# A change to a kernel

A Trainium2 kernel in raw Bass. Each change is traced through the code before it is run; then its result is given, and at the end why.

## The inputs

The reference program's inputs, by name, type and shape:

~~~text
L0_attn_x: float32 [8, 512, 128]
L0_attn_w_qkv: float32 [128, 384]
L0_attn_w_out: float32 [128, 128]
L0_attn_b_out: float32 [128]
L0_ffn_router_w: float32 [8, 128]
L0_ffn_w_gate: float32 [8, 128, 256]
L0_ffn_w_up: float32 [8, 128, 256]
L0_ffn_w_down: float32 [8, 256, 128]
L1_attn_W: float32 [128, 384]
L1_attn_b: float32 [384]
L1_ffn_U1: float32 [128, 32]
L1_ffn_V1: float32 [32, 512]
L1_ffn_b1: float32 [512]
L1_ffn_U2: float32 [512, 32]
L1_ffn_V2: float32 [32, 128]
L1_ffn_b2: float32 [128]
~~~

## The kernel

This version passes the check below. Parts that the changes do not touch are left out, as marked.

~~~python
from contextlib import ExitStack
import concourse.bass as bass
from concourse import mybir
F32 = mybir.dt.float32
F32R = mybir.dt.float32r
I32 = mybir.dt.int32
U32 = mybir.dt.uint32
ALU = mybir.AluOpType
ACT = mybir.ActivationFunctionType
AX_X = mybir.AxisListType.X
P = 128
B, T, D = 8, 512, 128
NT = T // P
EPS = 1e-5
class Norm:
    def __init__(self, nc, ctx, name, src, const, xt_ps, x=None):
        self.nc, self.src, self.const, self.xt_ps = nc, src, const, xt_ps
        sb = lambda n, s, d=F32: ctx.enter_context(nc.sbuf_tensor(f"{name}_{n}", s, d))
        sem = lambda n: ctx.enter_context(nc.semaphore(f"{name}_{n}"))
# ... lines 20 to 31 left out
        self.xn_done = [sem(f"xn_done{k}") for k in range(2)]
        self.xt_done = [sem(f"xt_done{k}") for k in range(2)]
    def load(self, sp, at, x_free):
        u, pair, par = at.u, at.pair, at.par
# ... lines 36 to 41 left out
        nc, u, pair, par = self.nc, at.u, at.pair, at.par
# ... lines 43 to 51 left out
    def root(self, pool, at):
        nc, u, pair, par = self.nc, at.u, at.pair, at.par
        pool.wait_ge(self.var_done, u + 1)
        nc.gpsimd.tensor_tensor(self.var[par][:], self.mv[par][:, :, 1], self.const["eps"][:, 0:NT],
                                ALU.add).then_inc(self.eps_added, 1)
# ... lines 57 to 59 left out
    def normalise(self, dve, at):
        nc, u, pair, par = self.nc, at.u, at.pair, at.par
# ... lines 62 to 67 left out
        last.then_inc(self.xn_done[par], 1)
    def transpose(self, pe, at):
        nc, u, pair, par = self.nc, at.u, at.pair, at.par
        pe.wait_ge(self.xn_done[par], pair + 1)
# ... lines 72 to 75 left out
class Unit:
    def __init__(self, pair, par, n, ways=2):
        self.pair, self.par, self.n, self.ways, self.u = pair, par, n, ways, pair * ways + par
    def after(self, k):
        pair, par = self.pair + (self.par + k) // self.ways, (self.par + k) % self.ways
        if isinstance(pair, int) and not 0 <= pair < self.n // self.ways:
            return None
        return Unit(pair, par, self.n, self.ways)
def skewed(engine, iteration, lead, lag=0, n=B, ways=2):
# ... lines 85 to 87 left out
    with engine.Fori(first, last) as pair:
# ... lines 89 to 102 left out
def make_constants(nc, ctx):
    sb = lambda n, s, d=F32: ctx.enter_context(nc.sbuf_tensor(n, s, d))
    const = dict(eps=sb("eps", [P, 8]), minus_half=sb("minus_half", [P, 8]), ident=sb("ident", [P, P]))
    zeroed = ctx.enter_context(nc.semaphore("ident_zeroed"))
    with nc.Block() as block:
        @block.gpsimd
        def _(pool):
            nc.gpsimd.memset(const["eps"][:], EPS)
            nc.gpsimd.memset(const["minus_half"][:], -0.5)
            nc.gpsimd.memset(const["ident"][:], 0.0).then_inc(zeroed, 1)
            pool.wait_ge(zeroed, 1)
# ... lines 114 to 119 left out
def make_ffn_weights(nc, ctx, U1, V1, b1, U2, V2, b2):
    sb = lambda n, s, d=F32: ctx.enter_context(nc.sbuf_tensor(f"ffn_{n}", s, d))
    w = dict(u1=sb("u1", [P, 4, R]), v1=sb("v1", [P, FF]), v1_hi=sb("v1_hi", [P, FF], F32R),
             v1_stack=sb("v1_stack", [P, FF], F32R), b1=sb("b1", [P, FC]), u2=sb("u2", [P, FC, R]),
             v2=sb("v2", [P, D]), v2_half=sb("v2_half", [P, D]), b2=sb("b2", [P, D]),
             b2_half=sb("b2_half", [P, D]))
    loaded = ctx.enter_context(nc.semaphore("ffn_weights_loaded"))
    split = ctx.enter_context(nc.semaphore("ffn_v1_split"))
    def load(pool):
# ... lines 129 to 137 left out
        nc.gpsimd.tensor_scalar_mul(w["v2_half"][:], w["v2"][:], 0.5).then_inc(split, 1)
        pool.wait_ge(split, 1)
        nc.gpsimd.tensor_scalar_mul(w["b2_half"][:], w["b2"][:], 0.5).then_inc(split, 1)
        pool.wait_ge(split, 2)
        nc.gpsimd.tensor_copy(w["v1_hi"][:], w["v1"][:]).then_inc(split, 1)
        pool.wait_ge(split, 3)
        for g in range(4):
# ... lines 145 to 150 left out
            last.then_inc(split, 1)
            pool.wait_ge(split, 4 + g)
    return w, load
def ffn_stage(nc, name, src, dst, const, w, routed=None):
    with ExitStack() as ctx:
        sb = lambda n, s, d=F32: ctx.enter_context(nc.sbuf_tensor(f"{name}_{n}", s, d))
        ps = lambda n, s: ctx.enter_context(nc.psum_tensor(f"{name}_{n}", s, F32))
        sem = lambda n: ctx.enter_context(nc.semaphore(f"{name}_{n}"))
        xt_ps = ps("xt_ps", [P, T])
        norm = Combined(nc, ctx, name, src, const, xt_ps, *routed) if routed else \
            Norm(nc, ctx, name, src, const, xt_ps)
        xt = [sb(f"xt{k}", [P, T]) for k in range(2)]
        xb = [sb(f"xb{k}", [P, NT, D]) for k in range(2)]
        rank = [sb(f"rank{k}", [P, T], F32R) for k in range(2)]
        hid = [sb(f"hid{c}", [P, T]) for c in range(FC)]
        low = [sb(f"low{k}", [P, T]) for k in range(2)]
# ... lines 167 to 169 left out
        low_ps = ps("low_ps", [P, T])
        out_ps = [ps(f"out_ps{k}", [P, NT, D]) for k in range(2)]
        xt_copied, rank_done, rank_hi, rank_lo = [sem(n) for n in ("xt_copied", "rank_done", "rank_hi", "rank_lo")]
        hid_done, gelu_done, low_done, low_copied = [sem(n) for n in ("hid_done", "gelu_done", "low_done", "low_copied")]
        out_done = sem("out_done")
        xb_done = [sem(f"xb_done{k}") for k in range(2)]
# ... lines 176 to 181 stand in the diff
                def iteration(t):
                    if at := t.after(3):
                        if routed:
                            norm.load(sp, at)
                        else:
                            norm.load(sp, at, xb_done)
                    if at := t.after(0):
                        sp.wait_ge(y_done[at.par], at.pair + 1)
                        sp.dma_start(dst_v[at.u], y[at.par][:]).then_inc(y_stored[at.par], 16)
                skewed(sp, iteration, lead=3)
                for par in range(2):
                    sp.wait_ge(y_stored[par], 16 * (B // 2))
            @block.gpsimd
            def _(pool):
                def iteration(t):
                    if routed and (at := t.after(3)):
# ... lines 198 to 208 stand in the diff
                def iteration(t):
                    if at := t.after(0):
                        pe.wait_ge(rank_lo, at.u + 1)
                        for c in range(FC):
                            pe.wait_ge(gelu_done, at.u * FC + max(c - 1, 0))
                            nc.tensor.matmul(hid_ps[c % 2][:], w["v1_stack"][:, c * P:(c + 1) * P],
# ... lines 215 to 219 left out
                    if at := t.after(0):
# ... lines 221 to 226 left out
                        pe.wait_ge(y_done[at.par], at.pair)
                        for i in range(NT):
                            last = nc.tensor.matmul(out_ps[at.par][:, i, :], low[at.par][:, i * P:(i + 1) * P],
# ... lines 230 to 235 left out
            def _(act):
                def iteration(t):
# ... lines 238 to 245 left out
                    if at := t.after(1):
                        act.wait_ge(rank_done, at.u + 1)
                        nc.scalar.copy(rank[at.par][:], rank_ps[:]).then_inc(rank_hi, 1)
                    if at := t.after(0):
                        act.wait_ge(low_done, at.u + 1)
                        nc.scalar.copy(low[at.par][:], low_ps[:]).then_inc(low_copied, 1)
                    if at := t.after(2):
                        act.wait_ge(norm.xt_done[at.par], at.pair + 1)
                        nc.scalar.copy(xt[at.par][:], xt_ps[:]).then_inc(xt_copied, 1)
                skewed(act, iteration, lead=2)
            @block.vector
            def _(dve):
                def iteration(t):
                    if at := t.after(2):
                        if routed:
                            norm.combine(dve, at, xb_done, 1)
                        norm.statistics(dve, at)
                    if at := t.after(1):
                        dve.wait_ge(rank_hi, at.u + 1)
                        nc.vector.tensor_tensor(rank[at.par][64:P, :], rank_ps[64:P, :],
                                                rank[at.par][64:P, :].bitcast(F32),
                                                ALU.subtract).then_inc(rank_lo, 1)
                    if routed and (at := t.after(4)):
# ... lines 269 to 274 stand in the diff
                        dve.wait_ge(y_stored[at.par], 16 * at.pair)
                        nc.vector.tensor_tensor(y[at.par][:], out_ps[at.par][:], xb[at.par][:],
                                                ALU.add).then_inc(y_done[at.par], 1)
                skewed(dve, iteration, lead=4 if routed else 2)
MASKED = -9000000000000000.0
def make_causal_weights(nc, ctx, W, bias):
    sb = lambda n, s, d=F32: ctx.enter_context(nc.sbuf_tensor(f"causal_{n}", s, d))
    w = dict(w=sb("w", [P, 3 * D]), bias=sb("bias", [P, 3]), bq=sb("bq", [P, 1]), bv=sb("bv", [P, D]),
             mask=sb("mask", [P, P]))
    loaded = ctx.enter_context(nc.semaphore("causal_weights_loaded"))
    made = ctx.enter_context(nc.semaphore("causal_constants_made"))
    def load(pool):
# ... lines 287 to 299 left out
def causal_stage(nc, name, src, dst, const, w):
    SCALE = float(D) ** -0.5
    with ExitStack() as ctx:
        sb = lambda n, s, d=F32: ctx.enter_context(nc.sbuf_tensor(f"{name}_{n}", s, d))
        ps = lambda n, s: ctx.enter_context(nc.psum_tensor(f"{name}_{n}", s, F32))
        sem = lambda n: ctx.enter_context(nc.semaphore(f"{name}_{n}"))
        xt_ps = ps("xt_ps", [P, T])
        norm = Norm(nc, ctx, name, src, const, xt_ps)
# ... lines 308 to 322 left out
        (xt_copied, q_done, k_done, v_done, q_copied, k_copied, v_copied, res_done, score_done, mask_added,
         max_done, exp_done, prob_t_done, prob_t_copied, value_done, inv_done) = [
            sem(n) for n in ("xt_copied", "q_done", "k_done", "v_done", "q_copied", "k_copied", "v_copied",
                             "res_done", "score_done", "mask_added", "max_done", "exp_done", "prob_t_done",
                             "prob_t_copied", "value_done", "inv_done")]
        copying = sem("copying")
        res_copied = [sem(f"res_copied{k}") for k in range(2)]
        y_done = [sem(f"y_done{k}") for k in range(2)]
        y_stored = [sem(f"y_stored{k}") for k in range(2)]
        dst_v = dst.rearrange("b (i p) d -> b p i d", p=P)
        with nc.Block() as block:
            @block.sync
            def _(sp):
                def iteration(t):
                    if at := t.after(3):
                        norm.load(sp, at, res_copied)
                    if at := t.after(0):
                        sp.wait_ge(y_done[at.par], at.pair + 1)
# ... lines 341 to 345 left out
            def _(pool):
                def iteration(t):
                    if at := t.after(2):
                        norm.root(pool, at)
                        pool.wait_ge(norm.xn_done[at.par], at.pair + 1)
                        pool.wait_ge(y_done[at.par], at.pair)
# ... lines 352 to 355 left out
            def _(pe):
# ... lines 357 to 374 left out
                def iteration(t):
# ... lines 376 to 400 left out
                    if now:
# ... lines 402 to 404 left out
                        pe.wait_ge(y_done[1 - now.par], now.pair + now.par)
# ... lines 406 to 415 left out
            def _(act):
# ... lines 417 to 423 left out
                def iteration(t):
# ... lines 425 to 432 left out
                    if now:
                        exponential(now, 2)
                        exponential(now, 3)
                        for i in (0, 1, 2, 3):
                            act.wait_ge(prob_t_done, now.u * NT + i + 1)
                            act.wait_ge(value_done, now.u * NT + max(i - 1, 0))
                            nc.scalar.copy(prob_t[i % 2][:, 0:i + 1, :],
                                           prob_t_ps[i % 2][:, 0:i + 1, :]).then_inc(prob_t_copied, 1)
                    if ahead := t.after(2):
                        act.wait_ge(norm.xt_done[ahead.par], ahead.pair + 1)
                        nc.scalar.copy(xt[ahead.par][:], xt_ps[:]).then_inc(xt_copied, 1)
                skewed(act, iteration, lead=2)
            @block.vector
            def _(dve):
                def row_max(at, i):
                    n = (i + 1) * P
                    dve.wait_ge(score_done, at.u * NT + i + 1)
                    nc.vector.tensor_tensor(score_ps[i % 2][:, i * P:n], score_ps[i % 2][:, i * P:n],
                                            w["mask"][:], ALU.add).then_inc(mask_added, 1)
# ... lines 452 to 454 left out
                def iteration(t):
# ... lines 456 to 463 left out
                    if nxt:
                        dve.wait_ge(k_done, nxt.u + 1)
                        nc.vector.tensor_scalar(k_[nxt.par][:], k_ps[:], w["bias"][:, 1:2], None,
                                                ALU.add).then_inc(k_copied, 1)
                    if now:
                        row_max(now, 3)
                    if nxt:
                        dve.wait_ge(v_done, nxt.u + 1)
                        nc.vector.tensor_tensor(v[nxt.par][:], qv_ps[:].rearrange("p (i d) -> p i d", i=NT),
                                                w["bv"][:].unsqueeze(1).to_broadcast([P, NT, D]),
                                                ALU.add).then_inc(v_copied, 1)
                    if ahead:
                        norm.normalise(dve, ahead)
                    if now:
                        dve.wait_ge(exp_done, (now.u + 1) * NT)
                        nc.vector.reciprocal(inv_sum[now.par][:], row_sum[now.par][:]).then_inc(inv_done, 1)
                        dve.wait_ge(inv_done, now.u + 1)
# ... lines 481 to 483 left out
                        for i in range(NT):
                            last = nc.vector.scalar_tensor_tensor(
                                y[now.par][:, i, :], out_ps[:, i, :], inv_sum[now.par][:, i:i + 1],
                                res[now.par][:, i, :], ALU.mult, ALU.add)
                        last.then_inc(y_done[now.par], 1)
                skewed(dve, iteration, lead=2)
H = 16
DH = D // H
SLOTS = H // 2
PARTS = 4
MAX_ROW = PARTS * DH
KROWS = 64
HALF = SLOTS // 2
# ... lines 497 to 503 stand in the diff
        pool.dma_start(w["qk"][:], wqk).then_inc(loaded, 16)
        for n in range(2):
            rot = w["rot"][:, n, :].rearrange("p (a e c) -> p a e c", e=2, c=DH // 2 * SLOTS)
            plain = wqk[:, n, :].rearrange("p (a e c) -> p a e c", e=2, c=DH // 2 * SLOTS)
            for e in range(2):
                pool.dma_start(rot[:, :, e, :], plain[:, :, 1 - e, :]).then_inc(loaded, 16)
        pool.dma_start(w["v"][:], wv).then_inc(loaded, 16)
        pool.dma_start(w["o"][:], wo).then_inc(loaded, 16)
        pool.dma_start(w["bo"][:], bo.partition_broadcast(P)).then_inc(loaded, 16)
        pool.dma_start(w["cos"][:], cos).then_inc(loaded, 16)
        pool.dma_start(w["sin"][:], sin).then_inc(loaded, 16)
        nc.gpsimd.memset(w["k_rest"][:], 0.0).then_inc(zeroed, 1)
        for low in range(2):
# ... lines 517 to 522 stand in the diff
    def __init__(self, nc, ctx, name, const, xt_ps, x, given):
        super().__init__(nc, ctx, name, None, const, xt_ps, x)
        self.given = given
    def wait_for_x(self, dve, at):
        dve.wait_ge(self.given[at.par], at.pair + 1)
def heads_stage(nc, name, src, whole_src, dst, const, w, r, slots, w_route, r_next, slots_next):
# ... lines 529 to 534 left out
    TAKE, STATISTICS, NORMALISE = 1, 49, 58
    ROUTE_STATISTICS, ROUTE_NORMALISE, ROUTE_XT, LOGITS, COUNT, EXPONENT = 48, 53, 56, 60, 24, 5
    with ExitStack() as ctx:
        sb = lambda n, s, d=F32: ctx.enter_context(nc.sbuf_tensor(f"{name}_{n}", s, d))
        ps = lambda n, s: ctx.enter_context(nc.psum_tensor(f"{name}_{n}", s, F32))
        sem = lambda n: ctx.enter_context(nc.semaphore(f"{name}_{n}"))
        misc_ps = ps("misc_ps", [P, T])
        norm = Combined(nc, ctx, name, src, const, misc_ps, r, slots)
# ... lines 543 to 547 left out
        qx = [sb(f"qx{k}", [P, SLOTS, T], F32R) for k in range(2)]
        kx = [sb(f"kx{k}", [P, SLOTS, T], F32R) for k in range(2)]
        vx = [sb(f"vx{k}", [P, NT, H, 32]) for k in range(2)]
# ... lines 551 to 554 left out
        inv_sum = sb("inv_sum", [P, NT, H])
        o = [sb(f"o{i}", [P, H, DH]) for i in range(NT)]
        oT = sb("oT", [P, T])
        y = [sb(f"y{k}", [P, NT, D]) for k in range(2)]
        max_ps = [ps(f"max_ps{k}", [P, 2, T]) for k in range(2)]
        score_ps = [ps(f"score_ps{k}", [P, T]) for k in range(2)]
# ... lines 561 to 570 stand in the diff
        y_done = [sem(f"y_done{k}") for k in range(2)]
        y_stored = [sem(f"y_stored{k}") for k in range(2)]
        expanded = [[sem(f"expanded{k}{half}") for half in range(2)] for k in range(2)]
        m_placed = [[sem(f"m_placed{k}{half}") for half in range(2)] for k in range(2)]
        kept = [sem(f"kept{k}") for k in range(2)]
        y_norm = Kept(nc, ctx, f"{name}_y_norm", const, misc_ps, y, y_done)
# ... lines 577 to 583 left out
        spilled = nc.dram_tensor(f"{name}_spilled", [2, 2, 2, 3, DH, SLOTS, T], F32).ap()
# ... lines 585 to 593 left out
        with nc.Block() as block:
            @block.sync
            def _(sp):
                def place_max(at, half):
# ... lines 598 to 601 left out
                    for par in range(2):
                        row = 64 * par + MAX_ROW
                        sp.dma_start(qx[at.par][row:row + 1, half * HALF:(half + 1) * HALF, :].bitcast(F32),
                                     max_spilled[at.par, half, par].rearrange("s i q -> s (i q)").unsqueeze(0)
                                     ).then_inc(m_placed[at.par][half], 16)
                def spill(at):
                    for n in range(2):
                        sp.wait_ge(lo_done, at.u * 2 + n + 1)
                        for half in range(2):
                            sp.wait_ge(expanded[at.par][half], EXPANDS * at.pair)
                        for part, source in enumerate((hi[n], lo[n], hi[n])[:2 + n]):
# ... lines 613 to 620 stand in the diff
                            for pair in range(2):
                                to = 64 * par + 2 * DH * pair
                                start = pair if n else 0
                                sp.dma_start(wide[at.par][to:to + 2 * DH, slots, :].bitcast(F32),
                                             spilled[at.par, n, par, start:start + 2, :, slots, :]
                                             .rearrange("l d s t -> (l d) s t")).then_inc(expanded[at.par][half], 16)
                    sp.wait_ge(k_filled, 1)
                    for par in range(2):
                        row = 64 * par + MAX_ROW
                        sp.dma_start(qx[at.par][row:row + 1, slots, :].bitcast(F32),
                                     kx[0][MAX_ROW + 1:MAX_ROW + 2, 0:HALF, :].bitcast(F32)).then_inc(expanded[at.par][half], 16)
                def iteration(t):
                    if at := t.after(4):
                        norm.load(sp, at)
                    if at := t.after(0):
                        sp.wait_ge(y_done[at.par], at.pair)
# ... lines 637 to 647 left out
                    if at := t.after(-1):
                        sp.wait_ge(y_done[at.par], at.pair + 1)
# ... lines 650 to 661 left out
            def _(pool):
                def iteration(t):
                    if at := t.after(0):
                        pool.wait_ge(res_loaded[at.par], 16 * (at.pair + 1))
                        nc.gpsimd.tensor_tensor(res[at.par][:], res[at.par][:],
                                                w["bo"][:].unsqueeze(1).to_broadcast([P, NT, D]),
                                                ALU.add).then_inc(res_done[at.par], 1)
                    if at := t.after(2):
                        for n in range(2):
                            pool.wait_ge(sin_done, at.u * 2 + n + 1)
                            pool.wait_ge(lo_done, at.u * 2 + n)
                            nc.gpsimd.tensor_tensor(rotated[:], by_cos[:], by_sin[:], ALU.add).then_inc(rope_done, 1)
# ... lines 674 to 686 left out
            def _(pe):
                def values(at, s):
# ... lines 689 to 694 left out
                    for j in range(4):
                        last = nc.tensor.matmul(value_ps[32 * j:32 * j + 32, :], vx[at.par][:, c, 4 * g + j, :],
                                                prob[4 * (s % 2) + j][:], start=(c == 0), stop=(c == NT - 1))
                    last.then_inc(set_done[s % 2], 1)
                def score(at, k):
                    head, c = 4 * (k // 16) + k % 4, k // 4 % NT
                    places = score_places(at)
                    pe.wait_ge(exp_done, at.u * STEPS + max(k - len(places) + 1, 0))
                    if k % (STEPS // 2) == 0:
                        pe.wait_ge(m_placed[at.par][k // (STEPS // 2)], 32 * (at.pair + 1))
                    nc.tensor.matmul(places[k % len(places)], rows(kx[at.par], head)[:, c * P:(c + 1) * P],
                                     rows(qx[at.par], head), start=True, stop=True).then_inc(score_done, 1)
# ... lines 707 to 714 stand in the diff
                    for i in range(2):
                        tile = 2 * (n % 2) + i
                        last = nc.tensor.matmul(
                            max_ps[n % 2][:, i, :], rows(qx[at.par], head)[:, tile * P:(tile + 1) * P],
                            rows(kx[at.par], head), start=True, stop=True)
                    last.then_inc(max_done, 1)
# ... lines 721 to 726 left out
                def iteration(t):
                    past, prev, now, nxt, ahead = [t.after(n) for n in range(-2, 3)]
                    for k in range(STEPS):
# ... lines 730 to 776 left out
                        if prev and k in NORM:
# ... lines 778 to 787 left out
                            pe.wait_ge(o_done, prev.u * NT + i)
# ... lines 789 to 791 left out
                            last.then_inc(turned, 1)
                        if nxt and k == M_A:
                            if prev:
                                pe.wait_ge(o_done, (prev.u + 1) * NT)
# ... lines 796 to 798 left out
                        if prev and k == BACK:
                            if nxt:
                                pe.wait_ge(m_negated, nxt.u * 2 + 1)
                            pe.wait_ge(o_done, (prev.u + 1) * NT)
# ... lines 803 to 805 left out
                            last.then_inc(back_done, 1)
                        if prev and k == PROJECT:
                            pe.wait_ge(back_copied, prev.u + 1)
# ... lines 809 to 811 left out
                            last.then_inc(project_done, 1)
# ... lines 813 to 818 left out
            def _(act):
                def iteration(t):
                    past, prev, now, nxt, ahead = [t.after(n) for n in range(-2, 3)]
                    for k in range(STEPS):
                        if now:
# ... lines 824 to 828 left out
                            nc.scalar.activation(prob[k % 8][:], places[k % len(places)], ACT.Exp,
                                                 scale=float(DH) ** -0.5).then_inc(exp_done, 1)
                        if k % 16 == 3:
                            g = k // 16 - 1
                            at = now if g >= 0 else prev
                            if at:
                                g %= 4
                                act.wait_ge(set_done[1], at.u * (SETS // 2) + 2 * g + 2)
                                if at.after(-2):
                                    act.wait_ge(turned, (at.u - 1) * NT)
                                nc.scalar.copy(ot[at.par][g][:], value_ps[:]).then_inc(ot_copied, 1)
                        if prev and k == BACK + 1:
                            act.wait_ge(back_done, prev.u + 1)
                            nc.scalar.copy(oT[:], misc_ps[:]).then_inc(back_copied, 1)
                        if past and k == EXPONENT:
                            router.exponent(act, past)
                        if prev and k == ROUTE_XT + 1:
                            router.copy_xt(act, prev)
                        if ahead and k == XT + 1:
                            act.wait_ge(norm.xt_done[ahead.par], ahead.pair + 1)
# ... lines 849 to 854 stand in the diff
                                act.wait_ge(spill_done[1 - ahead.par], SPILLS * (ahead.pair + ahead.par))
                                nc.scalar.copy(hi[n][:], rotated[:]).then_inc(hi_done, 1)
                for par in range(2):
                    for low in range(2):
                        row = 64 * low + MAX_ROW
                        nc.scalar.copy(kx[par][row:row + 32, :, :].rearrange("p s t -> p (s t)"),
                                       w["k_rest"][row:row + 32, :].to_broadcast([32, SLOTS * T])).then_inc(k_filled, 1)
                skewed(act, iteration, lead=2, lag=2)
            @block.vector
            def _(dve):
# ... lines 865 to 868 left out
                def iteration(t):
                    past, prev, now, nxt, ahead, normed, fetched = [t.after(n) for n in range(-2, 5)]
                    for k in range(STEPS):
# ... lines 872 to 881 left out
                        if nxt and k == V + 1:
# ... lines 883 to 885 left out
                            nc.vector.tensor_copy(vx[nxt.par][:, :, :, 0:DH],
                                                  misc_ps[:].rearrange("p (i h d) -> p i h d", i=NT, h=H)
                                                  ).then_inc(v_copied, 1)
                        for n, at_step in ((0, Q + 1), (1, K + 1)):
                            if ahead and k == at_step:
                                dve.wait_ge(qk_done, ahead.u * 4 + 2 * n + 1)
                                dve.wait_ge(rope_done, ahead.u * 2 + n)
                                nc.vector.tensor_tensor(by_cos[:], misc_ps[:], w["cos"][:], ALU.mult).then_inc(cos_done, 1)
                        for n, at_step in ((0, QR + 1), (1, KR + 1)):
                            if ahead and k == at_step:
                                dve.wait_ge(qk_done, ahead.u * 4 + 2 * n + 2)
                                nc.vector.tensor_tensor(by_sin[:], misc_ps[:], w["sin"][:], ALU.mult).then_inc(sin_done, 1)
                        if prev and k - 1 in NORM:
                            i = NORM.index(k - 1)
                            dve.wait_ge(turned, prev.u * NT + i + 1)
                            wide = misc_ps[:].rearrange("p (h c) -> p h c", c=32)
                            nc.vector.reciprocal(inv_sum[:, i, :], wide[:, :, DH]).then_inc(inv_done, 1)
                            dve.wait_ge(inv_done, prev.u * NT + i + 1)
                            dve.wait_ge(back_done, prev.u)
                            nc.vector.tensor_tensor(o[i][:], wide[:, :, 0:DH],
                                                    inv_sum[:, i, :].unsqueeze(2).to_broadcast([P, H, DH]),
                                                    ALU.mult).then_inc(o_done, 1)
                        if nxt and k == M_A + 1:
                            negate(nxt, 0)
                        if prev and k == PROJECT + 1:
                            dve.wait_ge(project_done, prev.u + 1)
                            dve.wait_ge(y_stored[prev.par], 16 * prev.pair)
                            dve.wait_ge(res_done[prev.par], prev.pair + 1)
                            nc.vector.tensor_tensor(y[prev.par][:], misc_ps[:].rearrange("p (i d) -> p i d", i=NT),
                                                    res[prev.par][:], ALU.add).then_inc(y_done[prev.par], 1)
                        if fetched and k == TAKE:
                            norm.take(dve, fetched)
# ... lines 918 to 923 left out
                        if past and k == COUNT + 1:
                            router.positions(dve, past)
                        if past and k == COUNT + 4:
                            router.gates(dve, past)
                        if normed and k == STATISTICS:
                            norm.combine(dve, normed, kept, 16)
# ... lines 930 to 942 stand in the diff
HID = 256
BF16 = mybir.dt.bfloat16
REGION = P + B * T
TILES = 2 * B * T // P + E
LOWEST = -3.0e38
X_ROWS = E * REGION
# ... lines 949 to 959 left out
def make_route_constants(nc, ctx, router, slots):
    sb = lambda n, s, d=F32: ctx.enter_context(nc.sbuf_tensor(f"route_{n}", s, d))
# ... lines 962 to 966 left out
    with nc.Block() as block:
        @block.sync
        def _(sp):
            sp.dma_start(w["router"][:], router).then_inc(loaded, 16)
            sp.wait_ge(filled, 1)
            for layer in slots:
                sp.dma_start(layer["x"].rearrange("(e r) d -> r e d", e=E)[0:P],
                             w["zero"][:].unsqueeze(1).to_broadcast([P, E, D])).then_inc(loaded, 16)
# ... lines 975 to 988 left out
    sb = lambda n, s, d=F32: ctx.enter_context(nc.sbuf_tensor(f"{name}_{n}", s, d))
    return dict(sent=sb("sent", [P, B * NT, 2]), at=sb("at", [P, B * NT, 2], U32), gate=sb("gate", [P, B * NT, 2]),
                count=sb("count", [P, E]), expert=sb("expert", [1, TILES], I32), start=sb("start", [1, TILES], I32))
class Router:
    def __init__(self, nc, ctx, name, norm, w, r, slots, logit_ps, ahead_ps, total_ps):
        sb = lambda n, s, d=F32: ctx.enter_context(nc.sbuf_tensor(f"{name}_{n}", s, d))
        sem = lambda n: ctx.enter_context(nc.semaphore(f"{name}_{n}"))
        self.nc, self.norm, self.w, self.r, self.slots = nc, norm, w, r, slots
# ... lines 997 to 1018 left out
    def copy_xt(self, act, at):
        act.wait_ge(self.norm.xt_done[at.par], at.pair + 1)
        act.wait_ge(self.logit_done, at.u)
        self.nc.scalar.copy(self.xt[:], self.norm.xt_ps[:]).then_inc(self.xt_copied, 1)
# ... lines 1023 to 1030 left out
    def choose(self, dve, at):
# ... lines 1032 to 1037 left out
        for j, values in enumerate((self.logit, self.rest)):
# ... lines 1039 to 1041 left out
            V.tensor_tensor(self.same[:], values[:], top[:, :, j:j + 1].to_broadcast(wide),
# ... lines 1043 to 1048 left out
            V.tensor_tensor(chosen[:, :, j, :], self.rank[:], self.best[:].to_broadcast(wide),
                            ALU.is_equal).then_inc(self.choice, 1)
            dve.wait_ge(self.choice, done + 5)
            if j == 0:
                V.scalar_tensor_tensor(self.rest[:], chosen[:, :, 0, :], LOWEST, self.logit[:], ALU.mult,
                                       ALU.add).then_inc(self.choice, 1)
                dve.wait_ge(self.choice, done + 6)
        V.tensor_tensor(self.both[:], chosen[:, :, 0, :], chosen[:, :, 1, :], ALU.add).then_inc(self.both_done, 1)
        V.tensor_scalar_max(self.clamped[:], top[:], -87.0).then_inc(self.top_clamped, 1)
    def count(self, pe, at):
# ... lines 1059 to 1062 left out
        for i in range(NT - 1):
            nc.tensor.matmul(self.ahead_ps[:, i + 1:, :], ones[:],
                             both[:, i:i + 1, :].to_broadcast([P, NT - 1 - i, E]), start=False, stop=(i == NT - 2))
# ... lines 1066 to 1068 left out
    def positions(self, dve, at):
        V, r = self.nc.vector, self.r
        dve.wait_ge(self.ahead_done, at.u + 1)
        V.tensor_tensor(self.place[:], self.ahead_ps, r["count"][:].unsqueeze(1).to_broadcast([P, NT, E]),
                        ALU.add).then_inc(self.position, 1)
        dve.wait_ge(self.position, at.u * 3 + 1)
        V.tensor_tensor(r["count"][:], r["count"][:], self.total_ps, ALU.add).then_inc(self.count_done, 1)
        V.tensor_tensor(self.mine[:], self.chosen[:], self.place[:].unsqueeze(2).to_broadcast([P, NT, 2, E]),
                        ALU.mult).then_inc(self.position, 1)
        dve.wait_ge(self.position, at.u * 3 + 2)
        V.tensor_reduce(self.spot[:], self.mine[:], AX_X, ALU.add).then_inc(self.position, 1)
# ... lines 1080 to 1086 left out
    def gates(self, dve, at):
# ... lines 1088 to 1093 left out
        V.tensor_tensor(self.gate_sum[:], self.power[:, :, 0:1], self.power[:, :, 1:2],
                        ALU.add).then_inc(self.gating, 1)
        dve.wait_ge(self.gating, at.u * 5 + 3)
        V.tensor_scalar(self.twice[:], self.gate_sum[:], 1e-10, 2.0, ALU.add, ALU.mult).then_inc(self.gating, 1)
# ... lines 1098 to 1100 left out
        V.tensor_tensor(self.r["gate"][:, bass.ds(at.u * NT, NT), :], self.power[:],
                        self.gate_sum[:].to_broadcast([P, NT, 2]), ALU.mult)
# ... lines 1103 to 1110 left out
def route_stage(nc, name, src, const, w, r, slots, load):
    with ExitStack() as ctx:
        ps = lambda n, s: ctx.enter_context(nc.psum_tensor(f"{name}_{n}", s, F32))
        norm = Norm(nc, ctx, f"{name}_norm", src, const, ps("xt_ps", [P, T]))
        router = Router(nc, ctx, name, norm, w, r, slots, ps("logit_ps", [P, NT, E])[:],
                        ps("ahead_ps", [P, NT, E])[:], ps("total_ps", [P, E])[:])
        with nc.Block() as block:
            @block.sync
            def _(sp):
                def iteration(t):
                    if at := t.after(2):
                        norm.load(sp, at, norm.xn_done)
# ... lines 1123 to 1163 left out
def finish_routes(nc, ctx, name, w, r, slots, experts, clear):
    sb = lambda n, s, d=F32: ctx.enter_context(nc.sbuf_tensor(f"{name}_{n}", s, d))
# ... lines 1166 to 1168 left out
    with ExitStack() as inner:
        sb = lambda n, s, d=F32: inner.enter_context(nc.sbuf_tensor(f"{name}_{n}", s, d))
        sem = lambda n: inner.enter_context(nc.semaphore(f"{name}_{n}"))
# ... lines 1172 to 1181 left out
        with nc.Block() as block:
# ... lines 1183 to 1188 left out
            def _(act):
                act.wait_ge(experts["loaded"], 3 * 16)
                for k in range(CHUNKS):
                    nc.scalar.copy(hi[:, chunk(k), :], plain[:, chunk(k), :]).then_inc(hi_done, 1)
            @block.vector
            def _(dve):
# ... lines 1195 to 1205 left out
                for e in range(E):
                    last = V.tensor_reduce(ends[:, e:e + 1], tiles[:, 0:e + 1], AX_X, ALU.add)
                then(last)
                then(V.scalar_tensor_tensor(offset[:], ends[:], -float(P), r["count"][:], ALU.mult, ALU.add))
                then(V.tensor_tensor(jump[:], offset[:, 1:], offset[:, 0:E - 1], ALU.subtract))
                then(V.tensor_scalar(tile[:], w["tile"][:], 1.0, ends[:, E - 1:E], ALU.add, ALU.min))
                then(V.tensor_scalar_add(tile[:], tile[:], -1.0))
                then(V.tensor_tensor(behind[:], tile[:].unsqueeze(2).to_broadcast([P, TILES, E - 1]),
                                     ends[:, 0:E - 1].unsqueeze(1).to_broadcast([P, TILES, E - 1]), ALU.is_ge))
                then(V.tensor_tensor(jumped[:], behind[:], jump[:].unsqueeze(1).to_broadcast([P, TILES, E - 1]),
                                     ALU.mult))
                then(V.tensor_reduce(summed[:], jumped[:], AX_X, ALU.add))
                then(V.scalar_tensor_tensor(start[:], tile[:], float(P), summed[:], ALU.mult, ALU.add))
                V.tensor_scalar_add(r["start"][:], start[0:1, :], offset[0:1, 0:1])
                then(V.tensor_reduce(tile[:], behind[:], AX_X, ALU.add))
# ... lines 1221 to 1223 left out
                then(V.tensor_tensor(passed[:], sent.unsqueeze(2).to_broadcast(wide),
                                     w["base"][:, 1:].unsqueeze(1).to_broadcast(wide), ALU.is_ge))
                then(V.tensor_tensor(skipped[:], passed[:], jump[:].unsqueeze(1).to_broadcast(wide), ALU.mult))
                then(V.tensor_reduce(rests[:], skipped[:], AX_X, ALU.add))
                then(V.tensor_scalar_add(rests[:], rests[:], offset[:, 0:1]))
                V.tensor_tensor(r["at"][:].rearrange("p i j -> p (i j)"), sent, rests[:], ALU.subtract)
# ... lines 1230 to 1234 left out
def expert_stage(nc, name, const, w, r, slots, beside):
    WAYS, AHEAD = 8, 6
    with ExitStack() as ctx:
        sb = lambda n, s, d=F32: ctx.enter_context(nc.sbuf_tensor(f"{name}_{n}", s, d))
        ps = lambda n, s: ctx.enter_context(nc.psum_tensor(f"{name}_{n}", s, F32))
        sem = lambda n: ctx.enter_context(nc.semaphore(f"{name}_{n}"))
# ... lines 1241 to 1253 left out
        xt_done, hi_done, lo_done, up_done, silu_done, h_done, ht_done, ht_copied, y_done, y_copied = [
            sem(n) for n in ("xt_done", "hi_done", "lo_done", "up_done", "silu_done", "h_done", "ht_done",
                             "ht_copied", "y_done", "y_copied")]
        with nc.Block() as block:
            @block.sync
            def _(sp):
                def iteration(t):
                    if at := t.after(AHEAD):
                        if t.after(AHEAD - WAYS):
                            sp.wait_ge(xt_done, t.u + AHEAD - WAYS + 1)
                        row = sp.value_load(r["start"][0:1, bass.ds(at.u, 1)], min_val=0, max_val=X_ROWS - P)
                        sp.dma_start(x[at.par][:], slots["x"][bass.ds(row, P), :]).then_inc(x_loaded[at.par], 16)
# ... lines 1266 to 1277 left out
            def _(pe):
                expert_of = [pe.alloc_register(f"{name}_expert{k}") for k in range(WAYS)]
                def iteration(t):
# ... lines 1281 to 1302 left out
                    if at := t.after(-2):
# ... lines 1304 to 1311 left out
                        last.then_inc(y_done, 1)
                skewed(pe, iteration, lead=2, lag=2, n=TILES, ways=WAYS)
            @block.scalar
            def _(act):
                def iteration(t):
# ... lines 1317 to 1322 left out
                    if at := t.after(-1):
                        act.wait_ge(ht_done, at.u + 1)
                        if at.after(-2):
                            act.wait_ge(y_done, at.u - 1)
                        nc.scalar.copy(ht[at.par % 2][:], ht_ps[at.par % 2][:]).then_inc(ht_copied, 1)
                    if at := t.after(2):
                        act.wait_ge(xt_done, at.u + 1)
                        nc.scalar.copy(hi[at.par % 2][:], xt_ps[at.par % 2][:]).then_inc(hi_done, 1)
                skewed(act, iteration, lead=2, lag=1, n=TILES, ways=WAYS)
            @block.vector
            def _(dve):
                def iteration(t):
# ... lines 1335 to 1345 left out
                    if at := t.after(-2):
                        dve.wait_ge(y_done, at.u + 1)
# ... lines 1348 to 1350 left out
class Combined(Norm):
    def __init__(self, nc, ctx, name, src, const, xt_ps, r, slots):
        super().__init__(nc, ctx, name, src, const, xt_ps)
        sb = lambda n, s, d=F32: ctx.enter_context(nc.sbuf_tensor(f"{name}_{n}", s, d))
        sem = lambda n: ctx.enter_context(nc.semaphore(f"{name}_{n}"))
        self.r, self.slots, self.gathered = r, slots, slots["gathered"]
        self.before = [sb(f"before{k}", [P, NT, D]) for k in range(2)]
# ... lines 1358 to 1363 left out
        u, pair, par = at.u, at.pair, at.par
# ... lines 1365 to 1368 left out
        nc, u, pair, par = self.nc, at.u, at.pair, at.par
# ... lines 1370 to 1372 left out
        nc.vector.tensor_copy(self.place[par][:], self.r["at"][:, bass.ds(u * NT, NT), :]).then_inc(self.taken, 1)
    def gather(self, pool, at):
        nc, u, pair, par = self.nc, at.u, at.pair, at.par
# ... lines 1376 to 1384 left out
    def combine(self, dve, at, x_free, step):
        nc, u, pair, par = self.nc, at.u, at.pair, at.par
        dve.wait_ge(self.x_loaded[par], 16 * (pair + 1))
        dve.wait_ge(self.gathered[par], 16 * 2 * NT * (pair + 1))
        for i in range(NT):
            last = nc.vector.scalar_tensor_tensor(self.before[par][:, i, :], self.result[par][:, i, 0, :],
                                                  self.gate[par][:, i, 0:1], self.before[par][:, i, :],
                                                  ALU.mult, ALU.add)
# ... lines 1393 to 1395 left out
        for i in range(NT):
            last = nc.vector.scalar_tensor_tensor(self.x[par][:, i, :], self.result[par][:, i, 1, :],
                                                  self.gate[par][:, i, 1:2], self.before[par][:, i, :],
                                                  ALU.mult, ALU.add)
# ... lines 1400 to 1402 left out
def macaron_kernel(nc, x, w_qk, w_v, w_out, b_out, cos, sin, router, w_gate, w_up, w_down, w_causal, b_causal,
# ... lines 1404 to 1406 left out
    def make_slots(name):
        sem = lambda n: whole.enter_context(nc.semaphore(f"{name}_{n}"))
# ... lines 1409 to 1416 left out
    with ExitStack() as whole:
# ... lines 1418 to 1422 left out
        with ExitStack() as first:
            r_a = make_tables(nc, first, "moe_a_tables")
            w_heads, load_heads = make_heads_weights(nc, first, w_qk, w_v, w_out, b_out, cos, sin)
# ... lines 1426 to 1440 left out
def _rope_tables():
# ... lines 1442 to 1447 left out
    return rows(np.cos(angles).astype(np.float32)), rows(np.sin(angles).astype(np.float32) * sign)
def kernel(**inputs):
# ... lines 1450 to 1454 left out
    cos, sin = _rope_tables()
    laid = dict(
        x=given["L0_attn_x"],
        w_qk=w_qkv[:, :2 * D].reshape(D, 2, HEADS // 2, 2, D_HEAD).transpose(0, 1, 3, 4, 2).reshape(D, 2, D),
        w_v=w_qkv[:, 2 * D:], w_out=given["L0_attn_w_out"], b_out=given["L0_attn_b_out"], cos=cos, sin=sin,
# ... lines 1460 to 1473 left out
~~~

## The check

Each version is built for the chip and then run in the instruction-level simulator with its race detector on. The run must end, and the outputs must be finite and agree with the reference within bounds. A version can fail by a data race, a semaphore race, a deadlock, NaN or inf, wrong values, a read of memory that it has not written, or a refusal by the build. The simulator fills memory that was never written with NaN and refuses most reads of bytes that still belong to an earlier tile. The race detector takes semaphore waits and drains, with what follows from them, as order. Queue order serves between TensorE's matmuls and transposes, except in the row-tile case below; on another engine it does not order a compute instruction's write after an earlier compute instruction's read, whatever the distance. It also counts as data races, when nothing orders them, two engines on one PSUM bank and 32-partition quadrant, reads included; two matmuls from different row tiles of one tiling mode into one bank and quadrant; and two Pool instructions in which different Q7 cores both read or both write the same 16 partitions, the cores being counted from each operand's start partition. A wait on an engine's compute instruction covers its earlier compute instructions. Most reads of SBUF or PSUM bytes last written under another tensor's name are refused, padding included.

## Change 1, to the kernel above

~~~diff
--- before.py
+++ after.py
@@ -176,6 +176,11 @@
         y_done = [sem(f"y_done{k}") for k in range(2)]
         y_stored = [sem(f"y_stored{k}") for k in range(2)]
         dst_v = dst.rearrange("b (i p) d -> b p i d", p=P)
+        def add_bias(engine, ops, at):
+            engine.wait_ge(norm.xn_done[at.par], at.pair + 1)
+            engine.wait_ge(y_done[at.par], at.pair)
+            ops.tensor_tensor(xb[at.par][:], norm.x[at.par][:], w["b2_half"][:].unsqueeze(1).to_broadcast([P, NT, D]),
+                              ALU.add).then_inc(xb_done[at.par], 1)
         with nc.Block() as block:
             @block.sync
             def _(sp):
@@ -198,11 +203,8 @@
                         norm.gather(pool, at)
                     if at := t.after(2):
                         norm.root(pool, at)
-                        pool.wait_ge(norm.xn_done[at.par], at.pair + 1)
-                        pool.wait_ge(y_done[at.par], at.pair)
-                        nc.gpsimd.tensor_tensor(xb[at.par][:], norm.x[at.par][:],
-                                                w["b2_half"][:].unsqueeze(1).to_broadcast([P, NT, D]),
-                                                ALU.add).then_inc(xb_done[at.par], 1)
+                        if not routed:
+                            add_bias(pool, nc.gpsimd, at)
                 skewed(pool, iteration, lead=3 if routed else 2)
             @block.tensor
             def _(pe):
@@ -269,6 +271,8 @@
                         norm.take(dve, at)
                     if at := t.after(2):
                         norm.normalise(dve, at)
+                    if routed and (at := t.after(2)):
+                        add_bias(dve, nc.vector, at)
                     if at := t.after(0):
                         dve.wait_ge(out_done, at.u + 1)
                         dve.wait_ge(xb_done[at.par], at.pair + 1)
@@ -497,7 +501,7 @@
 def make_heads_weights(nc, ctx, wqk, wv, wo, bo, cos, sin):
     sb = lambda n, s, d=F32: ctx.enter_context(nc.sbuf_tensor(f"heads_{n}", s, d))
     w = dict(qk=sb("qk", [P, 2, D]), rot=sb("rot", [P, 2, D]), v=sb("v", [P, D]), o=sb("o", [P, D]),
-             bo=sb("bo", [P, D]), cos=sb("cos", [P, T]), sin=sb("sin", [P, T]), k_rest=sb("k_rest", [P, 1]))
+             bo=sb("bo", [P, D]), cos=sb("cos", [P, T]), sin=sb("sin", [P, T]), k_rest=sb("k_rest", [P, 1]), q_rest=sb("q_rest", [P, 1]))
     loaded = ctx.enter_context(nc.semaphore("heads_weights_loaded"))
     zeroed = ctx.enter_context(nc.semaphore("heads_k_rest_zeroed"))
     def load(pool):
@@ -517,6 +521,9 @@
             row = 64 * low + MAX_ROW
             pool.wait_ge(zeroed, low + 1)
             nc.gpsimd.memset(w["k_rest"][row:row + 1, :], 1.0).then_inc(zeroed, 1)
+        pool.wait_ge(zeroed, 3)
+        nc.gpsimd.memset(w["q_rest"][:], 0.0).then_inc(zeroed, 1)
+        pool.wait_ge(zeroed, 4)
         pool.wait_ge(loaded, 10 * 16)
     return w, load
 class Kept(Norm):
@@ -561,10 +568,10 @@
         value_ps = ps("value_ps", [P, T])
         names = ("xt_copied qk_done cos_done sin_done rope_done hi_done lo_done v_done v_copied "
                  "max_done row_max_done m_turned m_negated score_done exp_done value_done ot_copied "
-                 "turned inv_done o_done back_done back_copied project_done set_up k_filled")
+                 "turned inv_done o_done back_done back_copied project_done set_up k_filled q_filled")
         (xt_copied, qk_done, cos_done, sin_done, rope_done, hi_done, lo_done, v_done, v_copied,
          max_done, row_max_done, m_turned, m_negated, score_done, exp_done, value_done, ot_copied,
-         turned, inv_done, o_done, back_done, back_copied, project_done, set_up, k_filled) = [sem(n) for n in names.split()]
+         turned, inv_done, o_done, back_done, back_copied, project_done, set_up, k_filled, q_filled) = [sem(n) for n in names.split()]
         set_done = [sem(f"set_done{k}") for k in range(2)]
         res_loaded = [sem(f"res_loaded{k}") for k in range(2)]
         res_done = [sem(f"res_done{k}") for k in range(2)]
@@ -613,8 +620,10 @@
                             sp.dma_start(spilled[at.par, n, :, part].rearrange("a d s t -> a (d s) t"),
                                          source[:].bitcast(F32)).then_inc(spill_done[at.par], 16)
                 def expand(at, half):
-                    if isinstance(at.u, int) and at.u < 2:
-                        sp.wait_ge(set_up, at.u + 1)
+                    if isinstance(at.u, int) and at.u == 0:
+                        sp.wait_ge(set_up, 1)
+                    if isinstance(at.u, int) and at.u == 1:
+                        sp.wait_ge(q_filled, 2)
                     slots = slice(half * HALF, (half + 1) * HALF)
                     for n, wide in ((0, qx), (1, kx)):
                         for par in range(2):
@@ -707,8 +716,9 @@
                 def score_for_max(at, n):
                     head = n // 2
                     if n == 0 and isinstance(at.u, int) and at.u < 2:
-                        pe.wait_ge(set_up, at.u + 1)
+                        pe.wait_ge(set_up, 2)
                         pe.wait_ge(k_filled, 4)
+                        pe.wait_ge(q_filled, 2 * at.u)
                     if n % (ITEMS // 2) == 0:
                         pe.wait_ge(expanded[at.par][n // (ITEMS // 2)], EXPANDS * (at.pair + 1))
                     pe.wait_ge(row_max_done, at.u * ITEMS + max(n - 1, 0))
@@ -849,6 +859,12 @@
                             if nxt:
                                 act.wait_ge(v_done, nxt.u + 1)
                             nc.scalar.copy(xt[:], misc_ps[:]).then_inc(xt_copied, 1)
+                            if not nxt:
+                                for low in range(2):
+                                    row = 64 * low + MAX_ROW
+                                    nc.scalar.copy(qx[1][row:row + 32, :, :].rearrange("p s t -> p (s t)"),
+                                                   w["q_rest"][row:row + 32, :].to_broadcast([32, SLOTS * T])
+                                                   ).then_inc(q_filled, 1)
                         for n, at_step in ((0, QR + 5), (1, KR + 5)):
                             if ahead and k == at_step:
                                 act.wait_ge(rope_done, ahead.u * 2 + n + 1)
@@ -930,13 +946,15 @@
                             norm.statistics(dve, normed)
                         if normed and k == NORMALISE:
                             norm.normalise(dve, normed)
-                        if normed and k == NORMALISE + 1 and isinstance(normed.u, int) and normed.u < 2:
-                            par = normed.par
+                        if fetched and not normed and k == TAKE + 1:
                             for low in range(2):
                                 row = 64 * low + MAX_ROW
-                                nc.vector.memset(qx[par][row:row + 32, :, :].bitcast(F32), 0.0)
-                            nc.vector.memset(vx[par][:, :, :, DH + 1:32], 0.0)
-                            nc.vector.memset(vx[par][:, :, :, DH:DH + 1], 1.0).then_inc(set_up, 1)
+                                nc.vector.memset(qx[0][row:row + 32, :, :].bitcast(F32), 0.0)
+                            nc.vector.memset(vx[0][:, :, :, DH + 1:32], 0.0).then_inc(set_up, 1)
+                        if normed and not ahead and k == NORMALISE + 1:
+                            nc.vector.memset(vx[0][:, :, :, DH:DH + 1], 1.0)
+                            nc.vector.memset(vx[1][:, :, :, DH + 1:32], 0.0)
+                            nc.vector.memset(vx[1][:, :, :, DH:DH + 1], 1.0).then_inc(set_up, 1)
                 router.begin(dve)
                 skewed(dve, iteration, lead=4, lag=2)
 E = 8
~~~

### Trace

1. Hunks in order.
 - `add_bias(engine, ops, at)` is defined in `ffn_stage`. It waits on `norm.xn_done` and `y_done`, reads `norm.x` and `b2_half`, writes `xb[par]`, and increments `xb_done[par]`.
 - The Pool block of `ffn_stage` calls it only if `not routed`.
 - The Vector block of `ffn_stage` calls it if `routed`, for `t.after(2)`, between `norm.normalise` and the output addition.
 - `make_heads_weights` gains `q_rest` [P,1], a Pool memset and two waits on `zeroed`.
 - `heads_stage` gains a semaphore `q_filled`.
 - `expand` waits on `set_up` 1 for unit 0 and on `q_filled` 2 for unit 1.
 - `score_for_max` waits on `set_up` 2, `k_filled` 4 and `q_filled` 2·u.
 - ScalarE fills rows 32:64 and 96:128 of `qx[1]` from `q_rest`, when `ahead and not nxt`.
 - VectorE clears the same rows of `qx[0]` and columns of `vx[0]` at `TAKE + 1`, then sets the rest of `vx` at `NORMALISE + 1`.

2. Unrouted `add_bias`. The Pool call has the same two waits, operands and increment as the removed lines, after `norm.root`, at `t.after(2)`. The instruction stream is the same, so nothing moves there.

3. Routed `add_bias`, operands. Inputs `norm.x[par]` and `b2_half` are SBUF float32 tensors and the output `xb[par]` is SBUF; a VectorE `tensor_tensor` takes these, all starting at partition 0. `b2_half` is written by Pool in the weight load, and its `split` waits follow it there. Legality closes.

4. Routed `add_bias`, first wait. `engine.wait_ge(norm.xn_done[at.par], at.pair + 1)` is met by `last.then_inc(self.xn_done[par], 1)` in `normalise(dve, at)`, issued just before on the same queue for the same unit. VectorE may wait on its own earlier instruction, so this closes.

5. Routed `add_bias`, second wait, `engine.wait_ge(y_done[at.par], at.pair)`. Does anything increment that far before the wait? The only printed increment of the `ffn_stage` `y_done` is `ALU.add).then_inc(y_done[at.par], 1)` in the Vector block, under `t.after(0)`, after the new call in the same `iteration`.
 - `Unit.after(2)` with `ways=2` gives pair + (par + 2)//2 = pair + 1 and the same par.
 - t.u = −2: the call is for unit 0, pair 0, and waits for `y_done[0] >= 0`, which passes. The output part has no unit.
 - t.u = −1: unit 1, `y_done[1] >= 0`, passes.
 - t.u = 0: unit 2, pair 1, par 0. The wait is `y_done[0] >= 1`. That count comes only from the addition for unit 0, which is issued later in this very iteration. `y_done[0]` is 0.
 - t.u = 5, had it been reached: unit 7, pair 3, par 1, waits for `y_done[1] >= 3`, while units 1 and 3 have given 2 and unit 5 is the one behind the wait.
 - t.u = 6 and 7: `after(2)` is None, so no call is made.

6. Can the Vector queue pass the wait? The skill's PSUM page calls the VectorE queue strict FIFO, and the wait stands in the program of that one engine ahead of the only increment. So VectorE stops at t.u = 0 with six units still to come through it. Before the change, the Pool engine held this wait, and VectorE could go on to produce unit 0's `y`; moving it puts waiter and producer on one queue in the wrong order. The order also matters for data: `xb` has two buffers, and unit 2's write would come before unit 0's read of `xb[0]`.

7. The rest of the stage follows. SyncE's `sp.wait_ge(y_done[at.par], at.pair + 1)` for unit 0 never passes either, so nothing is stored. No other engine's printed line in this stage increments `y_done`. The calls of `ffn_stage` are in left-out lines; the `routed` branches, `Combined(... *routed)` and `lead=4 if routed` show that one is made with `routed` set, though that call itself is not printed.

8. Heads constants. `zeroed` goes 1 after the `k_rest` memset, 2 and 3 in the loop over `low`. Then `wait_ge(zeroed, 3)`, the `q_rest` memset raises it to 4, and `wait_ge(zeroed, 4)` passes. `q_rest` is fully written under its own name. `loaded` is untouched by these: qk, four rot, v, o, bo, cos, sin make ten, matching `10 * 16`. Growth is a single [P,1] tensor.

9. `qx[0]` and `vx[0]`. MAX_ROW = 4·8 = 32, so rows are 32:64 and 96:128, each starting a quadrant. `fetched and not normed` holds only at t.u = −4, the first trip of `lead=4`. Three kinds of write follow: two `qx[0]` memsets, then `vx[0]` with `set_up` to 1. A wait on that covers the earlier VectorE instructions, so `expand` of unit 0, which then writes row 32 and row 96, is ordered by `sp.wait_ge(set_up, 1)`.

10. `set_up` 2. `normed and not ahead` holds only at t.u = −3. Column DH of `vx[0]` and columns 8:32 of `vx[1]` are set, then 2. `pe.wait_ge(set_up, 2)` at n == 0 of unit 0 precedes the use of `vx`. The `v_copied` writes go to columns 0:DH, disjoint from these.

11. `qx[1]`. ScalarE's first trip is t.u = −2, where `ahead` is unit 0 and `nxt` is None; the two copies raise `q_filled` to 2. On later trips `nxt` exists until the end, where `ahead` is missing, so it happens once. Does the fill race with the row-32 and row-96 DMAs into `qx[1]`? `sp.wait_ge(q_filled, 2)` in `expand` of unit 1 orders them. The other expand DMAs write rows 0:32 and 64:96. For PE, `q_filled` 2·u is 0 at unit 0, which reads `qx[0]`, and 2 at unit 1. Does the fill depend on unit 1? It follows a `scalar.copy` of unit 0 at XT + 1, which needs no expand of unit 1. No cycle appears.

12. Forecast. The heads hunks hold together: every first write is waited for by a counted increment. The ffn hunk does not: at t.u = 0 the routed stage's VectorE waits for `y_done[0] >= 1`, and the sole increment is behind that wait on its own queue. This holds on every schedule. The early `xb` overwrite of step 6 cannot be reached, because the queue stops first. The run is expected to hang.

Verdict before the run: it deadlocks (chance of passing: 3 in 100).

### Result

The version deadlocked.

~~~text
DeadlockException: Deadlock detected!
simulate(): machine quiescent with 17 timeline(s) still parked — deadlock:
  Core 0: DVE waits for an instruction of its own.
  The program has branches, so an instruction said to be still to come may never run.
  Core 0: DVE is stuck at I-13322 (TensorTensor, kernel.py:182): ffn_a_y_done0 (Sem249) is 0 and must be >= 1. DVE I-13326 (TensorTensor, kernel.py:280) would add 1, but comes 2 instructions after this wait, on the same engine; 3 more instructions would add to it.
  Core 0: SP is stuck at
~~~

## Trying a fix

Steps 5 and 6 found this fault: `ffn_a_y_done0` at 0, needed at 1, is the VectorE wait for unit 2 in `add_bias` (I-13322), ahead of unit 0's output addition (I-13326). The printed message is cut at SP. The repair must put the producer first.

~~~diff
--- before.py
+++ after.py
@@ -272,6 +272,4 @@
                     if at := t.after(2):
                         norm.normalise(dve, at)
-                    if routed and (at := t.after(2)):
-                        add_bias(dve, nc.vector, at)
                     if at := t.after(0):
                         dve.wait_ge(out_done, at.u + 1)
@@ -280,4 +278,6 @@
                         nc.vector.tensor_tensor(y[at.par][:], out_ps[at.par][:], xb[at.par][:],
                                                 ALU.add).then_inc(y_done[at.par], 1)
+                    if routed and (at := t.after(2)):
+                        add_bias(dve, nc.vector, at)
                 skewed(dve, iteration, lead=4 if routed else 2)
 MASKED = -9000000000000000.0
~~~

Unit u's output addition now precedes unit u+2's `add_bias`, so its `y_done` wait is met and guards the read of `xb`. Unit u's `xb_done` comes two iterations before both the addition and the next `combine` on that buffer. Pool's `root` still waits for `var_done`, issued after the older `normalise`. The risks are a left-out line that leaned on Pool's removed waits, and the heads fills, which the deadlock may have hidden. A pass is likely. Chance of passing: 88 in 100.

The patched version passed the check.

The pass confirms that the routed call no longer deadlocks; the patched version was not run on a chip. The patch cures the fault and keeps the whole change. It gives up no overlap, because the `y_done` wait already required unit u's output addition before unit u+2's `add_bias`. The `var_done` increment stands in left-out lines, so its place in the forecast was inferred. No run tested a heads hunk alone, and no printed line shows another place to mend.

## Why change 1 failed

The rule comes from the code and the message: an engine cannot pass a wait whose increment only its own later instruction gives. Before the change Pool held this wait, so VectorE was free to reach the addition. The wait also guards `xb[0]`, which unit 0 reads and unit 2 overwrites. A chip would hang too: the skill's page on hangs names unsatisfiable semaphore waits as a cause, though no chip run is shown.

The trace in hindsight. The forecast was right, and steps 5 and 6 decided it. Step 9 miscounts with "Three kinds of write follow: two `qx[0]` memsets, then `vx[0]`": that is three instructions of two kinds, without effect on its finding. Step 7 inferred the routed call, which is itself in left-out lines, from the printed `routed` branches, and the message settles that it is made. The findings of steps 8 to 11 on the heads hunks agree with the patched version, which keeps those hunks and passed.

To carry over. When work with its waits moves from one engine to another in a loop, skewed or not, check for each moved wait whether its increment now comes from a later instruction of that same engine, starting with the first trip whose count is above zero.
